# Four-layer graph mixer: LSTM, graph attention, masked attention, spectral mixing

A Trainium2 kernel in raw Bass, and a series of changes to it. Each change is traced through the code, then its result is given.

The kernel carries 64 batch items through four residual mixers, with the running values kept in `X` and LayerNorm statistics in `stat`. The engines run separate programs in one `nc.Block()` and are ordered only by semaphores; a `Chain` makes VectorE wait for an instruction of its own. Items go in groups of four whose scratch tiles alternate between `T[0]` and `T[1]` by `g % 2`, while TensorE products pass through the eight PSUM banks. One-off products of the loaded inputs pass through `bank[2]` to `bank[6]`, counted by `pre_pe` when written and by `pre_sb` when copied out. A matrix chain counted by `wy_sb` and `wy_ps` runs between the first mixer and the attention loop over `SLOTS`, and each finished group leaves by a DMA behind `r_out`.

## The inputs

The reference program's inputs, by name, type and shape:

~~~text
x: float32 [64, 128, 128]
adj: float32 [128, 128]
L0_gnn_Wg0: float32 [128, 128]
L0_gnn_bg0: float32 [128]
L0_gnn_Wg1: float32 [128, 128]
L0_gnn_bg1: float32 [128]
L0_gnn_Wih: float32 [4, 512, 128]
L0_gnn_Whh: float32 [4, 512, 128]
L0_gnn_bih: float32 [4, 512]
L0_gnn_bhh: float32 [4, 512]
L1_gnn_W: float32 [128, 128]
L1_gnn_a: float32 [256, 1]
L2_gnn_Wqkv: float32 [128, 384]
L2_gnn_Wo: float32 [128, 128]
L3_gnn_W1: float32 [128, 128]
L3_gnn_b1: float32 [128]
L3_gnn_W2: float32 [128, 128]
L3_gnn_b2: float32 [128]
~~~

## The kernel

This version passes the check below. Parts that the changes do not touch are left out, as marked.

~~~python
from contextlib import ExitStack
import numpy as np
import concourse.bass as bass
from concourse import mybir
F32 = mybir.dt.float32
BF16 = mybir.dt.bfloat16
U32 = mybir.dt.uint32
ALU = mybir.AluOpType
ACT = mybir.ActivationFunctionType
AX = mybir.AxisListType
P = 128
B = 64
D = 128
GB = 4
NG = B // GB
W4 = GB * D
SKIPS = 4
ALPHA = 0.2
NEG = -1e30
EPS = 1e-5
BATCH = {1: 4, 2: 8, 3: 8, 4: 16}
STEPS = P - 2
POINTS = (32, 64)
KB = 16
NB = P // 2 // KB
PACE = (3, 3)
def ds(a, n):
    return slice(a, a + n)
def v4(t, s, f):
    return t[:, 0:s * 2 * f].rearrange("p (s c f) -> p s c f", s=s, c=2)
class Chain:
    def __init__(self, eng, sem, base=0):
        self.eng, self.sem, self.n = eng, sem, base
    def note(self, ins):
        self.n += 1
        ins.then_inc(self.sem, 1)
        return self.n
    def __call__(self, ins):
        self.eng.wait_ge(self.sem, self.note(ins))
STATS_AT = 0
PRE_AT = 6
FINISH_AT = 8
GRAPH_AT = 10
LSTM_AT = GRAPH_AT + NG + 2
def room(window, n):
    return (3 if n < 400 else 2) if window % 3 == 0 else 1
def gates(s):
    return (0, 2, 1, 3) if s else (0, 2, 3)
class Unit:
    def __init__(self, p, it, s, h):
        self.p, self.it, self.s, self.h = p, it, s, h
        self.gb, self.nw = BATCH[p], P // p
        self.n = self.gb * self.nw
        self.b0 = (2 * it + h) * self.gb
# ... lines 55 to 90 left out
UNITS = timetable()
PIECES_AT, GATES_AT, PRODUCT_AT, FINISH_UNIT_AT = {}, {}, {}, {}
# ... lines 93 to 99 left out
FIRST_MIXER_STEPS = max(STEPS, UNITS[-1].finish_at + 1)
HALVES = 2 * (NG + 1)
GAT_H, ATT_H = 0, HALVES + 2
N_HALVES = ATT_H + HALVES + 1
SLOTS = [("gat", k) for k in range(-1, NG + 1)] + [("root", 3)] + [("att", k) for k in range(-1, NG + 1)] + [("root", 4)]
def needs(slot):
    kind, k = slot
    if kind == "root":
        return (ATT_H if k == 3 else N_HALVES + 1) - 1
    h0 = GAT_H if kind == "gat" else ATT_H
    return h0 + (2 * k + 2 if k < NG else 2 * NG - 1)
def block_ends():
    ends, h = [], 0
    for ps in range(len(POINTS)):
        for b in range(NB):
            h += sum(1 for s in range(b * KB, (b + 1) * KB) if s % PACE[ps] == PACE[ps] - 1)
            ends.append(h)
        h += 2
    return ends
def slot_of_block(n):
    reach = block_ends()[n] + (0 if n % NB == NB - 1 else 2)
    return max(j for j in range(len(SLOTS)) if needs(SLOTS[j]) <= reach)
HIST_AFTER = max(j for j in range(len(SLOTS)) if needs(SLOTS[j]) <= block_ends()[NB - 1] + 2)
BLOCKS_AFTER = {}
for _n in range(len(POINTS) * NB):
    BLOCKS_AFTER.setdefault(slot_of_block(_n), []).append(_n)
def build(nc, A_, out_d):
    with ExitStack() as ctx:
        sb = lambda n, s, d=F32: ctx.enter_context(nc.sbuf_tensor(n, s, d))
        sem = lambda n: ctx.enter_context(nc.semaphore(n))
        sems = lambda names: [sem(n) for n in names.split()]
        bank = [ctx.enter_context(nc.psum_tensor(f"bank{i}", [P, 512], F32)) for i in range(8)]
        ident, ident2, low, upper, sup, ones, iota_f, limit_row = [sb(n, [P, P]) for n in "ident ident2 low upper sup ones iota_f limit_row".split()]
# ... lines 133 to 136 left out
        XI = [sb(f"XI{i}", [P, 5]) for i in range(2)]
        ST, GAM = sb("ST", [P, P, 5]), sb("GAM", [P, P])
        V = ST[:, :, 2]
# ... lines 140 to 151 left out
        minus, tiny, sq4 = sb("minus", [P, 2]), sb("tiny", [P, 2]), sb("sq4", [P, 2, 2])
        gq, msk, oneh, aF, aB, zf, zb, Z, Zn, sq, Y, U, UT = [sb(n, [P, P]) for n in "gq msk oneh aF aB zf zb Z Zn sq Y U UT".split()]
        en8, pc, qc, esg = sb("en8", [P, 8]), sb("pc", [P, 7]), sb("qc", [P, 7]), sb("esg", [P, 7])
        X, HT = sb("X", [P, B, D]), sb("HT", [P, NG, P, GB])
        adjT, wg0, wg1, w1T, w1, wo, l3w1, l3w2 = [sb(n, [P, P]) for n in "adjT wg0 wg1 w1T w1 wo l3w1 l3w2".split()]
        brow, bias0, bias1 = sb("brow", [1, 3, P]), sb("bias0", [P, P]), sb("bias1", [P, P])
        wih, whh = sb("wih", [P, SKIPS, 4, P]), sb("whh", [P, SKIPS, 4, P])
        bl, bias = sb("bl", [P, 2, SKIPS * 4]), sb("bias", [P, SKIPS * 4])
        avec, wa = sb("avec", [P, 2]), sb("wa", [P, 2])
        qkvT, mqk, wvo = sb("qkvT", [P, 3, P]), sb("mqk", [P, P]), sb("wvo", [P, P])
        l3b1, b2r, b2rep = sb("l3b1", [P, 1]), sb("b2r", [1, P]), sb("b2rep", [P, P])
        gmask, cmask = sb("gmask", [P, P]), sb("cmask", [P, P])
        stat = sb("stat", [P, B, 6])
        mean, var, dm, rootv, rstd, nbias = [sb(n, [P, B]) for n in "mean var dm rootv rstd nbias".split()]
        T = [[sb(f"T{i}{k}", [P, W4]) for k in range(6)] for i in range(2)]
        sm = [sb(f"sm{i}", [P, 16]) for i in range(2)]
        G = [sb(f"G{i}", [P, 4, 512]) for i in range(2)]
        C = [sb(f"C{i}", [P, 512]) for i in range(2)]
        H = [sb(f"H{i}", [P, 512]) for i in range(2)]
        HTf = HT[:, :, :, :].rearrange("p g t b -> p (g t b)")
        DL = [g[:, :, :].rearrange("p a b -> p (a b)") for g in G]
        PB = [HTf[:, ds(2304 * i, 2304)] for i in range(2)]
        prod = HTf[:, ds(4608, 2048)]
        c_adj, w_in = sems("c_adj w_in")
        x_in = [sem(f"x_in{k}") for k in range(4)]
        out_done = [sem("out_done0"), sem("out_done1")]
        s_pool, s_const, identb_ready = sems("s_pool s_const identb_ready")
        deg_ps, dinv_in, dinv_rt, dinv_rep, ln_r, ln_t = sems("deg_ps dinv_in dinv_rt dinv_rep ln_r ln_t")
        x_ready, a_ready, oh_ready, s_ready, gx_ready, sa_ready, root_ready, p_ready, k_ready, v3_ready, vr_ready, q_ready, wr_ready = sems(
            "x_ready a_ready oh_ready s_ready gx_ready sa_ready root_ready p_ready k_ready v3_ready vr_ready q_ready wr_ready")
        td_in, td_rep, wy_ps, wy_sb, wy_v = sems("td_in td_rep wy_ps wy_sb wy_v")
        m_ready, dl_ready, p_done, pr_ready, sgn_ready, sum_ps, hist_in, hist_ps = sems(
            "m_ready dl_ready p_done pr_ready sgn_ready sum_ps hist_in hist_ps")
        lam_rdy, lam_ps, nrm_in, nrm_rt, z_rdy, z_ps, y_rdy, u_ps, u_sb = sems("lam_rdy lam_ps nrm_in nrm_rt z_rdy z_ps y_rdy u_ps u_sb")
        ch_e, ch_r, ch_n, ch_p, tw_in, tw_done = sems("ch_e ch_r ch_n ch_p tw_in tw_done")
        stats_in, rstd_rt, ln_rdy, pre_pe, pre_sb = sems("stats_in rstd_rt ln_rdy pre_pe pre_sb")
        a_h, a_s0, a_u1, a_s1, a_b0, a_h1, a_s2, a_u2, a_s3, a_b1, a_out = [sem("a_" + n) for n in "h s0 u1 s1 b0 h1 s2 u2 s3 b1 out".split()]
        l_pe, l_act, l_ig, l_fc, l_c, l_t, l_h = [sem("l_" + n) for n in "pe act ig fc c t h".split()]
        st_T, st_x = sem("st_T"), sem("st_x")
        g_h, g_T, g_hT, g_w, g_wh, g_m, g_e, g_PT, g_pT, g_o, g_x = [sem("g_" + n) for n in "h T hT w wh m e PT pT o x".split()]
        q_h, q_T, q_hT, q_g, q_gT, q_s, q_v, q_vs, q_m, q_e, q_PT, q_pT, q_o, q_x = [sem("q_" + n) for n in "h T hT g gT s v vs m e PT pT o x".split()]
        r_h, r_s0, r_a, r_s1, r_hid, r_s2, r_o2, r_s3, r_out = [sem("r_" + n) for n in "h s0 a s1 hid s2 o2 s3 out".split()]
        blk = ctx.enter_context(nc.Block())
        def half4(t):
            return t[:, :].rearrange("p (b d) -> p b d", b=GB)
        def by_window(a, x):
            return a.rearrange("p (g w b) -> p g w b", g=x.gb // GB, b=GB)
        def at_place(x, place):
            return HT[:, ds(x.b0 // GB, x.gb // GB), place:place + (x.nw - 1) * x.p + 1:x.p, :]
        def gate_bank(k):
            return bank[2 + k % 5]
        @blk.sync
        def _(e):
            e.dma_start(adj[:, :], A_["adj"]).then_inc(c_adj, 16)
            for k in range(4):
                e.dma_start(X[:, ds(16 * k, 16), :], A_["x"][ds(16 * k, 16)].rearrange("b t d -> t b d")).then_inc(x_in[k], 16)
            for g in range(NG):
                e.wait_ge(r_out, g + 1)
                e.dma_start(out_d[ds(g * GB, GB)].rearrange("b t d -> t b d"), half4(T[g % 2][5])).then_inc(out_done[g % 2], 16)
            for s in out_done:
                e.wait_ge(s, 16 * NG // 2)
        @blk.gpsimd
        def _(e):
            e.memset(ones[:, :], 1.0).then_inc(s_pool, 1)
            e.memset(half[:, :], 0.5).then_inc(s_pool, 1)
            e.memset(minus[:, :], -0.5).then_inc(s_pool, 1)
            e.memset(tiny[:, :], 1e-30).then_inc(s_pool, 1)
            e.memset(neg_half[:, :], -0.5).then_inc(s_pool, 1)
            e.memset(ST[:, STEPS:P, :], 0.0).then_inc(s_pool, 1)
            e.memset(GAM[:, STEPS:P], 0.0).then_inc(s_pool, 1)
            e.iota(iota_f[:, :], pattern=[[1, P]], base=0, channel_multiplier=0, allow_small_or_imprecise_dtypes=True).then_inc(s_pool, 1)
            e.iota(limit[:, :], pattern=[[0, 1]], base=-P, channel_multiplier=2, allow_small_or_imprecise_dtypes=True).then_inc(s_pool, 1)
            e.iota(limit_row[:, :], pattern=[[2, P]], base=-P, channel_multiplier=0, allow_small_or_imprecise_dtypes=True).then_inc(s_pool, 1)
            e.iota(grid[:, :], pattern=[[1, POINTS[0]]], base=0, channel_multiplier=POINTS[0], allow_small_or_imprecise_dtypes=True).then_inc(s_pool, 1)
            e.wait_ge(s_pool, 11)
            for t, op, base, cm, st in ((ident, ALU.is_equal, 0, 1, -1), (low, ALU.is_gt, 0, 1, -1), (upper, ALU.is_gt, 0, -1, 1), (sup, ALU.is_equal, -1, -1, 1)):
                e.affine_select(out=t[:, :], in_=ones[:, :], compare_op=op, fill=0.0, base=base, pattern=[[st, P]], channel_multiplier=cm).then_inc(s_const, 1)
            e.wait_ge(s_const, 4)
            e.tensor_copy(out=identb[:, :], in_=ident[:, :]).then_inc(identb_ready, 1)
            e.tensor_copy(out=XI[0][:, 2:3], in_=ident[:, 1:2]).then_inc(oh_ready, 1)
            e.tensor_tensor(out=ident2[:, :], in0=ident[:, :], in1=ident[:, :], op=ALU.add).then_inc(s_const, 1)
            e.tensor_copy(out=low12[:, :, 0], in_=low[:, :]).then_inc(s_const, 1)
            e.tensor_tensor(out=low12[:, :, 1], in0=low[:, :], in1=low[:, :], op=ALU.add).then_inc(s_const, 1)
            e.wait_ge(dinv_in, 1)
            e.tensor_tensor(out=col["root"][:, :], in0=col["inv"][:, :], in1=half[:, :], op=ALU.pow).then_inc(dinv_rt, 1)
            e.wait_ge(dinv_rep, 1)
            for i in range(STEPS):
                e.wait_ge(sa_ready, i + 1)
                e.tensor_tensor(out=col["root"][:, :], in0=sa[:, 0:1], in1=neg_half[:, :], op=ALU.pow).then_inc(root_ready, 1)
                if i < STEPS - 1:
                    e.wait_ge(gx_ready, i)
                    e.wait_ge(p_ready, i)
                    e.tensor_copy(out=XI[(i + 1) % 2][:, 2:3], in_=ident[:, ds(i + 2, 1)]).then_inc(oh_ready, 1)
            for ps, f in enumerate(POINTS):
                def table(b):
                    n = ps * NB + b
                    if b == 0:
                        e.wait_ge(m_ready, ps + 1)
                    if n >= 2:
                        e.wait_ge(p_done, n - 1)
                    e.tensor_tensor(out=v4(DL[n % 2], KB, f), in0=M[:, 0:f].unsqueeze(1).unsqueeze(1).to_broadcast([P, KB, 2, f]),
                                    in1=d2[:, ds(b * KB, KB), :].unsqueeze(3).to_broadcast([P, KB, 2, f]), op=ALU.subtract).then_inc(dl_ready, 1)
                table(0)
                for b in range(NB):
# ... lines 256 to 269 left out
            TP = lambda o, a, b, op: e.tensor_tensor(out=o, in0=a, in1=b, op=op)
# ... lines 271 to 294 left out
        def _(e):
            for t, src in ((adjT, "adjT"), (wg0, "Wg0"), (wg1, "Wg1"), (w1T, "W1T"), (w1, "W1"), (wo, "Wo"), (l3w1, "L3W1"), (l3w2, "L3W2")):
                e.dma_start(t[:, :], A_[src]).then_inc(w_in, 16)
            e.dma_start(qkvT[:, :, :], A_["WqkvT"].rearrange("(j k) c -> k j c", j=3)).then_inc(w_in, 16)
            e.dma_start(brow[0:1, 0, :], A_["bg0"].rearrange("(a n) -> a n", a=1)).then_inc(w_in, 16)
            e.dma_start(brow[0:1, 1, :], A_["bg1"].rearrange("(a n) -> a n", a=1)).then_inc(w_in, 16)
            e.dma_start(b2r[0:1, :], A_["b2"].rearrange("(a n) -> a n", a=1)).then_inc(w_in, 16)
            e.dma_start(l3b1[:, 0:1], A_["b1"].rearrange("(n a) -> n a", a=1)).then_inc(w_in, 16)
            e.dma_start(avec[:, :], A_["aT"]).then_inc(w_in, 16)
            e.dma_start(wih[:, :, :, :], A_["WihT"].rearrange("s h (g o) -> h s g o", g=4)).then_inc(w_in, 16)
            e.dma_start(whh[:, :, :, :], A_["WhhT"].rearrange("s h (g o) -> h s g o", g=4)).then_inc(w_in, 16)
            e.dma_start(bl[:, 0, :], A_["bihT"]).then_inc(w_in, 16)
            e.dma_start(bl[:, 1, :], A_["bhhT"]).then_inc(w_in, 16)
            def ln(g, done):
                for b in range(g * GB, (g + 1) * GB):
                    i = e.activation(T[g % 2][0][:, ds(b % GB * D, D)], X[:, b, :], ACT.Relu, bias=nbias[:, b:b + 1], scale=rstd[:, b:b + 1])
                i.then_inc(done, 1)
            def copy(dst, src, done):
                e.copy(out=dst[:, :], in_=src[:, :]).then_inc(done, 1)
            def root(n):
                e.wait_ge(stats_in, n)
                e.activation(rootv[:, :], var[:, :], ACT.Sqrt).then_inc(rstd_rt, 1)
            for i in range(FIRST_MIXER_STEPS):
                if i == FINISH_AT:
                    root(1)
                    e.wait_ge(ln_rdy, 1)
                    ln(0, a_h)
                g = i - GRAPH_AT
                if 0 <= g - 1 < NG:
                    e.wait_ge(a_b0, g)
                    e.activation(T[(g - 1) % 2][2][:, :], T[(g - 1) % 2][5][:, :], ACT.Relu).then_inc(a_h1, 1)
                if 0 <= g < NG:
                    e.wait_ge(a_s0, g + 1)
                    copy(T[g % 2][1], bank[2], a_u1)
                if 0 <= g < NG - 1:
                    ln(g + 1, a_h)
                if 0 <= g - 1 < NG:
                    e.wait_ge(a_s2, g)
                    copy(T[(g - 1) % 2][3], bank[4], a_u2)
                if 0 <= g - 2 < NG:
                    e.wait_ge(a_b1, g - 1)
# ... lines 336 to 343 left out
                for w in range(3 * i, 3 * i + 3):
                    for x, q in GATES_AT.get(w, []):
                        gate, k, n = gates(x.s)[q], x.k0 + q, x.n
                        if x.index >= 2 and q == 0:
                            e.wait_ge(l_h, x.index - 1)
                        e.wait_ge(l_pe, k + 1)
                        e.activation(G[x.h][:, gate, 0:n], gate_bank(k)[:, 0:n], ACT.Tanh if gate == 2 else ACT.Sigmoid,
                                     bias=bias[:, 4 * (x.p - 1) + gate:4 * (x.p - 1) + gate + 1]).then_inc(l_act, 1)
            root(2)
            e.wait_ge(ln_rdy, 2)
            for j, (kind, k) in enumerate(SLOTS):
# ... lines 355 to 357 left out
                else:
# ... lines 359 to 361 left out
                    if 0 <= g < NG:
                        e.wait_ge(ms, g + 1)
                        for b in range(GB):
                            i = e.activation(T[g % 2][4][:, ds(b * P, P)], T[g % 2][3][:, ds(b * P, P)], ACT.Exp,
                                             bias=sm[g % 2][:, 4 + b:5 + b], accum_out=sm[g % 2][:, 8 + b:9 + b])
                        i.then_inc(es, 1)
                    if nx < NG:
                        ln(nx, hs)
                    if 0 <= g < NG:
                        e.wait_ge(PTs, g + 1)
                        copy(T[g % 2][5], bank[3 * (g % 2) + 2], pTs)
                    if nx < NG:
                        e.wait_ge(Ts, nx + 1)
                        copy(T[nx % 2][1], bank[3 * (nx % 2)], hTs)
                        e.wait_ge(ws, nx + 1)
                        copy(T[nx % 2][2], bank[3 * (nx % 2) + 1], whs)
                for n in BLOCKS_AFTER.get(j, []):
                    ps, b = divmod(n, NB)
# ... lines 380 to 384 left out
            for it in range(NG // 2):
# ... lines 386 to 391 left out
                for g in pair:
                    e.wait_ge(r_s1, g + 1)
                    e.activation(T[g % 2][2][:, :], bank[4 * (g % 2) + 1][:, :], ACT.Relu, bias=l3b1[:, 0:1]).then_inc(r_hid, 1)
        @blk.tensor
        def _(e):
            bc = lambda v: v.to_broadcast([P, P])
            mm = lambda out, l, r, start=True, stop=True: e.matmul(out, l, r, start=start, stop=stop)
            def each(dst, lhs, rhs):
                for b in range(GB):
                    i = mm(dst[:, ds(b * P, P)], lhs(b), rhs(b))
                return i
            def turn(dst, src):
                for b in range(GB):
                    i = e.transpose(dst[:, ds(b * P, P)], src[:, ds(b * P, P)], ident[:, :])
                return i
# ... lines 407 to 414 left out
            e.transpose(bank[0][:, 0:P], Ln[:, :], ident[:, :]).then_inc(ln_t, 1)
            def one_off():
                e.wait_ge(w_in, 16 * 18)
                mm(bank[2][0:1, 0:P], ones[:, 0:1], adjT[:, :]).then_inc(pre_pe, 1)
                mm(bank[3][:, 0:2], w1T[:, :], avec[:, :]).then_inc(pre_pe, 1)
                mm(bank[4][:, 0:P], qkvT[:, 0, :], qkvT[:, 1, :]).then_inc(pre_pe, 1)
                mm(bank[5][:, 0:P], qkvT[:, 2, :], wo[:, :]).then_inc(pre_pe, 1)
                mm(bank[6][:, 0:P], ones[0:1, :], b2r[0:1, :]).then_inc(pre_pe, 1)
            def one_off_biases():
                e.wait_ge(pre_sb, 5)
                mm(bank[3][:, ds(P, P)], brow[0:1, 2, :], brow[0:1, 0, :]).then_inc(pre_pe, 1)
                mm(bank[4][:, ds(P, P)], brow[0:1, 1, :], brow[0:1, 2, :]).then_inc(pre_pe, 1)
            def window(w):
                i, place = divmod(w, 3)
# ... lines 429 to 433 left out
                if place == 0 and 0 <= g < NG:
                    if g == 0:
                        e.wait_ge(pre_sb, 7)
                    e.wait_ge(a_h, g + 1)
                    each(bank[2], part(T[g % 2][0]), whole(adjT)).then_inc(a_s0, 1)
# ... lines 439 to 451 left out
                for x, q, state in PIECES_AT.get(w, []):
                    gate, k, n, h = gates(x.s)[q], x.k0 + q, x.n, x.h
                    o = gate_bank(k)[:, 0:n]
                    if not state:
                        if k == 0:
                            e.wait_ge(a_out, NG)
                        if q == 0 and x.needs is not None:
                            e.wait_ge(l_h, x.needs + 1)
                        if k >= 5:
# ... lines 461 to 495 left out
            def residual_turns(k):
                for g in range(3 * k, min(3 * k + 3, NG)):
                    if g >= 4:
                        e.wait_ge(st_x, g - 3)
                    for b in range(GB):
                        t = e.transpose(bank[4 + g % 4][:, ds(b * P, P)], HT[:, g, :, b], ident[:, :])
                    t.then_inc(st_T, 1)
            residual_turns(0)
            e.wait_ge(wy_sb, 4)
            e.transpose(bank[2][:, 0:P], Nm[:, :], ident[:, :]).then_inc(wy_ps, 1)
            for k in range(6):
                e.wait_ge(wy_sb, 6 + 3 * k)
                mm(bank[0][:, 0:P], NT[:, :], Nm[:, :]).then_inc(wy_ps, 1)
                mm(bank[1][:, 0:P], Nm[:, :], NT[:, :]).then_inc(wy_ps, 1)
                if k < 5:
                    residual_turns(k + 1)
                e.wait_ge(wy_sb, 8 + 3 * k)
                mm(bank[2][:, 0:P], Nm[:, :], XT[:, :]).then_inc(wy_ps, 1)
            e.wait_ge(wy_sb, 25)
            mm(bank[0][:, 0:P], TT_[:, :], VT[:, :]).then_inc(wy_ps, 1)
            e.wait_ge(wy_sb, 26)
            mm(bank[1][:, 0:P], D_[:, :], VT[:, :]).then_inc(wy_ps, 1)
            e.wait_ge(wy_sb, 27)
            e.wait_ge(identb_ready, 1)
            for j, (kind, k) in enumerate(SLOTS):
                if kind != "root":
                    es, PTs, hs, Ts, pTs, whs, os_ = ((g_e, g_PT, g_h, g_T, g_pT, g_wh, g_o) if kind == "gat" else
                                                      (q_e, q_PT, q_h, q_T, q_pT, q_vs, q_o))
                    g, nx = k - 1, k + 1
                    t, bk = T[g % 2], bank[3 * (g % 2):]
                    if 0 <= g < NG:
                        e.wait_ge(es, g + 1)
                        turn(bk[2], t[4]).then_inc(PTs, 1)
                    if nx < NG:
                        e.wait_ge(hs, nx + 1)
                        turn(bk[0], t[0]).then_inc(Ts, 1)
                    if 0 <= g < NG:
                        e.wait_ge(pTs, g + 1)
                        e.wait_ge(whs, g + 1)
                        each(bk[1], part(t[5]), part(t[2] if kind == "gat" else H[g % 2])).then_inc(os_, 1)
                    if nx < NG and kind == "gat":
                        e.wait_ge(g_hT, nx + 1)
                        if nx >= 2:
                            e.wait_ge(g_x, nx - 1)
                        each(bk[1], part(t[1]), whole(w1))
                        for b in range(GB):
                            mm(bk[0][:, b:b + 1], t[1][:, ds(b * P, P)], wa[:, 0:1])
                        mm(bk[2][:, :], bc(wa[:, 1:2]), t[1][:, :]).then_inc(g_w, 1)
                    elif nx < NG:
                        e.wait_ge(q_hT, nx + 1)
                        if nx >= 2:
                            e.wait_ge(q_x, nx - 1)
                        mm(bk[1][:, :], mqk[:, :], t[1][:, :]).then_inc(q_g, 1)
                        each(bk[0], part(t[1]), whole(wvo)).then_inc(q_v, 1)
                        e.wait_ge(q_gT, nx + 1)
                        each(bk[2], part(t[2]), part(t[1])).then_inc(q_s, 1)
                for n in BLOCKS_AFTER.get(j, []):
# ... lines 553 to 555 left out
                    for q in range(chunks):
                        i = mm(bank[7][:, :], identb[:, :], sg[n % 2][:, ds(512 * q, 512)], start=(b == 0 and q == 0), stop=(b == NB - 1 and q == chunks - 1))
                    i.then_inc(sum_ps, 1)
                if j == HIST_AFTER:
# ... lines 560 to 586 left out
        def _(e):
            c = lambda n: col[n][:, :]
            TT = lambda o, a, b, op: e.tensor_tensor(out=o, in0=a, in1=b, op=op)
            STT = lambda o, a, s, b, o0, o1: e.scalar_tensor_tensor(out=o, in0=a, scalar=s, in1=b, op0=o0, op1=o1)
            TS = lambda o, a, s1, s2, o0, o1=None: e.tensor_scalar(o, a, s1, s2, o0, *([o1] if o1 else []))
            link = Chain(e, ch_e)
            net = Chain(e, ch_n)
            def rows(b):
                return e.bn_stats(out=stat[:, b, :], in_=X[:, b, :])
            def stats_1():
                net(TT(mean[:, :], stat[:, :, 1], stat[:, :, 4], ALU.add))
                net(TT(dm[:, :], stat[:, :, 1], stat[:, :, 4], ALU.subtract))
                net(TT(var[:, :], stat[:, :, 2], stat[:, :, 5], ALU.add))
                net(TS(var[:, :], var[:, :], 1.0 / D, EPS, ALU.mult, ALU.add))
                net(TT(dm[:, :], dm[:, :], dm[:, :], ALU.mult))
                net(STT(var[:, :], dm[:, :], 0.25, var[:, :], ALU.mult, ALU.add))
                e.reciprocal(out=var[:, :], in_=var[:, :]).then_inc(stats_in, 1)
            def stats_2(n):
                e.wait_ge(rstd_rt, n)
                net(e.reciprocal(out=dm[:, :], in_=rootv[:, :]))
                net(TT(dm[:, :], dm[:, :], var[:, :], ALU.mult))
                net(TT(dm[:, :], dm[:, :], rootv[:, :], ALU.add))
                net(TS(rstd[:, :], dm[:, :], 0.5, None, ALU.mult))
                STT(nbias[:, :], mean[:, :], -0.5, rstd[:, :], ALU.mult, ALU.mult).then_inc(ln_rdy, 1)
            def one_off():
                net(TS(gmask[:, :], adj[:, :], 0.0, NEG, ALU.is_equal, ALU.mult))
                net(TS(cmask[:, :], upper[:, :], NEG, None, ALU.mult))
                net(TT(sq[:, :], ones[:, :], upper[:, :], ALU.subtract))
                net(TT(sq[:, :], sq[:, :], adj[:, :], ALU.mult))
                net(TT(cmask[:, :], cmask[:, :], sq[:, :], ALU.add))
                e.wait_ge(w_in, 16 * 18)
                net(TT(bias[:, :], bl[:, 0, :], bl[:, 1, :], ALU.add))
                e.wait_ge(pre_pe, 5)
                e.tensor_copy(out=brow[0:1, 2, :], in_=bank[2][0:1, 0:P]).then_inc(pre_sb, 1)
                e.tensor_copy(out=wa[:, :], in_=bank[3][:, 0:2]).then_inc(pre_sb, 1)
                e.tensor_copy(out=mqk[:, :], in_=bank[4][:, 0:P]).then_inc(pre_sb, 1)
                e.tensor_copy(out=wvo[:, :], in_=bank[5][:, 0:P]).then_inc(pre_sb, 1)
                e.tensor_copy(out=b2rep[:, :], in_=bank[6][:, 0:P]).then_inc(pre_sb, 1)
            def one_off_biases():
                e.wait_ge(pre_pe, 7)
                e.tensor_copy(out=bias0[:, :], in_=bank[3][:, ds(P, P)]).then_inc(pre_sb, 1)
                e.tensor_copy(out=bias1[:, :], in_=bank[4][:, ds(P, P)]).then_inc(pre_sb, 1)
            def first_mixer(i, place):
                g = i - GRAPH_AT
                j = i - STATS_AT
                if 0 <= j < 8:
                    e.wait_ge(x_in[j // 2], 16)
                    for b in range(8 * j + (0, 4, 6)[place], 8 * j + (4, 6, 8)[place]):
                        r = rows(b)
                    net(r)
                if place == 0 and i == PRE_AT + 1:
                    one_off()
                if place == 0 and i == PRE_AT + 3:
                    one_off_biases()
                if place == 0 and i == FINISH_AT:
                    stats_1()
                if place == 2 and i == FINISH_AT:
                    stats_2(1)
                if place == 0 and 0 <= g - 1 < NG:
                    e.wait_ge(a_s1, g)
                    TT(half4(T[(g - 1) % 2][5]), half4(bank[3]), bias0[:, :].unsqueeze(1).to_broadcast([P, GB, P]), ALU.add).then_inc(a_b0, 1)
                if place == 2 and 0 <= g - 2 < NG:
                    e.wait_ge(a_s3, g - 1)
                    TT(half4(T[g % 2][4]), half4(bank[5]), bias1[:, :].unsqueeze(1).to_broadcast([P, GB, P]), ALU.add).then_inc(a_b1, 1)
                if place == 2:
                    for x in PRODUCT_AT.get(i, []):
                        u, h, n = x.index, x.h, x.n
                        e.wait_ge(l_act, x.k0 + 2)
                        if u >= 2:
                            e.wait_ge(l_h, u - 1)
                        TT((T[h][2] if x.s else C[h])[:, 0:n], G[h][:, 0, 0:n], G[h][:, 2, 0:n], ALU.mult).then_inc(l_ig, 1)
                        if x.s:
                            e.wait_ge(l_act, x.k0 + 3)
                            TT(T[h][4][:, 0:n], G[h][:, 1, 0:n], C[h][:, 0:n], ALU.mult).then_inc(l_fc, 1)
                if i in FINISH_UNIT_AT:
                    x = FINISH_UNIT_AT[i]
                    u, h, n = x.index, x.h, x.n
                    if place == 0 and x.s:
                        e.wait_ge(l_fc, x.c)
                        e.wait_ge(l_ig, u + 1)
                        TT(C[h][:, 0:n], T[h][4][:, 0:n], T[h][2][:, 0:n], ALU.add).then_inc(l_c, 1)
                    if place == 1:
                        e.wait_ge(l_t, u + 1)
                        o = by_window(H[h][:, 0:n], x) if x.s < x.p - 1 else at_place(x, x.p - 1)
                        TT(o, by_window(G[h][:, 3, 0:n], x), by_window(T[h][3][:, 0:n], x), ALU.mult).then_inc(l_h, 1)
            def residual(g):
                e.wait_ge(st_T, g + 1)
                xg = X[:, ds(g * GB, GB), :]
                TT(xg, half4(bank[4 + g % 4]), xg, ALU.add).then_inc(st_x, 1)
                e.wait_ge(st_x, g + 1)
                for b in range(g * GB, (g + 1) * GB):
                    r = rows(b)
                net(r)
            def add_output(g, es, os_, xs):
                m, bk = sm[g % 2], bank[3 * (g % 2):]
                e.wait_ge(es, g + 1)
                net(e.reciprocal(out=m[:, 12:16], in_=m[:, 8:12]))
                e.wait_ge(os_, g + 1)
                for b in range(GB):
                    xb = X[:, g * GB + b, :]
                    i = STT(xb, bk[1][:, ds(b * P, P)], m[:, 12 + b:13 + b], xb, ALU.mult, ALU.add)
                i.then_inc(xs, 1)
                e.wait_ge(xs, g + 1)
                for b in range(g * GB, (g + 1) * GB):
                    r = rows(b)
                net(r)
            def gat_scores(g):
                t, bk, m = T[g % 2], bank[3 * (g % 2):], sm[g % 2]
                e.wait_ge(g_w, g + 1)
                net(e.tensor_copy(out=m[:, 0:GB], in_=bk[0][:, 0:GB]))
                for b in range(GB):
                    i = STT(t[3][:, ds(b * P, P)], bk[2][:, ds(b * P, P)], m[:, b:b + 1], gmask[:, :], ALU.add, ALU.add)
                net(i)
                net(STT(t[3][:, :], t[3][:, :], ALPHA, t[3][:, :], ALU.mult, ALU.max))
                e.tensor_reduce(out=m[:, 4:8], in_=half4(t[3]), axis=AX.X, op=ALU.max, negate=True).then_inc(g_m, 1)
            def att_scores(g):
                t, bk, m = T[g % 2], bank[3 * (g % 2):], sm[g % 2]
                e.wait_ge(q_v, g + 1)
                e.tensor_copy(out=H[g % 2][:, :], in_=bk[0][:, :]).then_inc(q_vs, 1)
                e.wait_ge(q_s, g + 1)
                net(STT(half4(t[3]), half4(bk[2]), float(D) ** -0.5, cmask[:, :].unsqueeze(1).to_broadcast([P, GB, P]), ALU.mult, ALU.add))
                e.tensor_reduce(out=m[:, 4:8], in_=half4(t[3]), axis=AX.X, op=ALU.max, negate=True).then_inc(q_m, 1)
# ... lines 709 to 788 left out
                    e.wait_ge(wr_ready, i + 1)
                    STT(A[:, rest], bank[7][:, rest], v3, A1[:, rest], ALU.mult, ALU.add).then_inc(a_ready, 1)
                    e.wait_ge(a_ready, i + 2)
            TT(W01[:, 0:P], A[:, :], ident[:, :], ALU.mult).then_inc(td_in, 1)
            TT(W01[:, P:2 * P], A[:, :], sup[:, :], ALU.mult).then_inc(td_in, 1)
            e.wait_ge(td_rep, 1)
            link.note(e.memset(de[:, 2 * P:2 * P + 1], 0.0))
            link(e.tensor_copy(out=de[:, 0:2 * P], in_=bank[3][:, 0:2 * P]))
            d, ee = de[:, 0:P], de[:, P + 1:2 * P + 1]
            w = Chain(e, wy_sb)
            w(TT(A1[:, :], GAM[:, :], ident[:, :], ALU.mult))
            w(e.reduce_sum(out=c("gcol"), in_=A1[:, :], axis=AX.X))
            e.wait_ge(wy_ps, 2)
            w(e.tensor_copy(out=VT[:, :], in_=bank[1][:, 0:P]))
            w(STT(Nm[:, :], bank[0][:, 0:P], c("gcol"), upper[:, :], ALU.mult, ALU.mult))
            residual(0)
            e.wait_ge(wy_ps, 3)
            w(e.tensor_copy(out=NT[:, :], in_=bank[2][:, 0:P]))
            w(TT(XT[:, :], ident[:, :], NT[:, :], ALU.subtract))
            for k in range(6):
                g = 3 * k + 1
                if g < NG:
                    residual(g)
                e.wait_ge(wy_ps, 3 + 3 * k + 2)
                w(e.tensor_copy(out=Nm[:, :], in_=bank[0][:, 0:P]))
                w(e.tensor_copy(out=NT[:, :], in_=bank[1][:, 0:P]))
                for g in (3 * k + 2, 3 * k + 3):
                    if g < NG:
                        residual(g)
                e.wait_ge(wy_ps, 3 + 3 * k + 3)
                w(TT(XT[:, :], bank[2][:, 0:P], XT[:, :], ALU.add))
# ... lines 820 to 1000 left out
            for it in range(NG // 2):
                pair = (2 * it, 2 * it + 1)
                for g in pair:
                    e.wait_ge(r_s2, g + 1)
                    TT(half4(T[g % 2][3]), half4(bank[4 * (g % 2) + 2]), b2rep[:, :].unsqueeze(1).to_broadcast([P, GB, P]), ALU.add).then_inc(r_o2, 1)
                for g in pair:
                    e.wait_ge(r_s3, g + 1)
                    if g >= 2:
                        e.wait_ge(out_done[g % 2], 16 * (g // 2))
                    TT(half4(T[g % 2][5]), half4(bank[4 * (g % 2) + 3]), X[:, ds(g * GB, GB), :], ALU.add).then_inc(r_out, 1)
def kernel(x, adj, L0_gnn_Wg0, L0_gnn_bg0, L0_gnn_Wg1, L0_gnn_bg1, L0_gnn_Wih, L0_gnn_Whh, L0_gnn_bih, L0_gnn_bhh,
           L1_gnn_W, L1_gnn_a, L2_gnn_Wqkv, L2_gnn_Wo, L3_gnn_W1, L3_gnn_b1, L3_gnn_W2, L3_gnn_b2):
# ... lines 1013 to 1026 left out
    A_ = {n: nc.dram_tensor(f"in_{n}", a.shape, F32, kind="ExternalInput").ap() for n, a in arrays.items()}
    out_d = nc.dram_tensor("out_x", (B, P, D), F32, kind="ExternalOutput").ap()
# ... lines 1029 to 1032 left out
~~~

## The check

Each version is built for the chip and then run in the instruction-level simulator with its race detector on. The run must end, and the outputs must be finite and agree with the reference within bounds. A version can fail by a data race (a PSUM bank conflict among them), a semaphore race, a deadlock, NaN or inf, wrong values, a read of memory that it has not written, or a refusal by the build. The simulator fills memory that was never written with NaN and refuses most reads of bytes that still belong to an earlier tile.

## Change 1, to the kernel above

This one passes the check and is taken as given; later changes start from it.

~~~diff
--- before.py
+++ after.py
@@ -185,6 +185,7 @@
         lam_rdy, lam_ps, nrm_in, nrm_rt, z_rdy, z_ps, y_rdy, u_ps, u_sb = sems("lam_rdy lam_ps nrm_in nrm_rt z_rdy z_ps y_rdy u_ps u_sb")
         ch_e, ch_r, ch_n, ch_p, tw_in, tw_done = sems("ch_e ch_r ch_n ch_p tw_in tw_done")
         stats_in, rstd_rt, ln_rdy, pre_pe, pre_sb = sems("stats_in rstd_rt ln_rdy pre_pe pre_sb")
+        st_zero, st_mean, st_copy, st_act, mask_rdy = sems("st_zero st_mean st_copy st_act mask_rdy")
         a_h, a_s0, a_u1, a_s1, a_b0, a_h1, a_s2, a_u2, a_s3, a_b1, a_out = [sem("a_" + n) for n in "h s0 u1 s1 b0 h1 s2 u2 s3 b1 out".split()]
         l_pe, l_act, l_ig, l_fc, l_c, l_t, l_h = [sem("l_" + n) for n in "pe act ig fc c t h".split()]
         st_T, st_x = sem("st_T"), sem("st_x")
@@ -217,6 +218,7 @@
             e.memset(minus[:, :], -0.5).then_inc(s_pool, 1)
             e.memset(tiny[:, :], 1e-30).then_inc(s_pool, 1)
             e.memset(neg_half[:, :], -0.5).then_inc(s_pool, 1)
+            e.memset(stat[:, :, :], 0.0).then_inc(st_zero, 1)
             e.memset(ST[:, STEPS:P, :], 0.0).then_inc(s_pool, 1)
             e.memset(GAM[:, STEPS:P], 0.0).then_inc(s_pool, 1)
             e.iota(iota_f[:, :], pattern=[[1, P]], base=0, channel_multiplier=0, allow_small_or_imprecise_dtypes=True).then_inc(s_pool, 1)
@@ -314,6 +316,29 @@
             def root(n):
                 e.wait_ge(stats_in, n)
                 e.activation(rootv[:, :], var[:, :], ACT.Sqrt).then_inc(rstd_rt, 1)
+            e.wait_ge(st_zero, 1)
+            for k in range(4):
+                e.wait_ge(x_in[k], 16)
+                if k >= 2:
+                    e.wait_ge(st_act, k - 1)
+                mine = [b for b in range(16 * k, 16 * k + 16) if b % 8 >= 4]
+                for b in mine:
+                    e.activation(T[k % 2][b % 16 // 8][:, ds(b % GB * D, D)], X[:, b, :], ACT.Copy, scale=1.0 / D, accum_out=stat[:, b, 1:2]).then_inc(st_mean, 1)
+                e.wait_ge(st_mean, 8 * (k + 1))
+                pairs = stat[:, ds(16 * k, 16), :].rearrange("p (c h) f -> p c h f", h=8)[:, :, 4:8, :]
+                e.copy(out=pairs[:, :, :, 4], in_=pairs[:, :, :, 1]).then_inc(st_copy, 1)
+                for b in mine:
+                    i = e.activation(T[k % 2][2 + b % 16 // 8][:, ds(b % GB * D, D)], X[:, b, :], ACT.Square, bias=stat[:, b, 1:2], scale=-1.0, accum_out=stat[:, b, 2:3])
+                i.then_inc(st_act, 1)
+            e.wait_ge(pre_pe, 5)
+            e.copy(out=brow[0:1, 2, :], in_=bank[2][0:1, 0:P]).then_inc(pre_sb, 1)
+            e.copy(out=wa[:, :], in_=bank[3][:, 0:2]).then_inc(pre_sb, 1)
+            e.copy(out=mqk[:, :], in_=bank[4][:, 0:P]).then_inc(pre_sb, 1)
+            e.copy(out=wvo[:, :], in_=bank[5][:, 0:P]).then_inc(pre_sb, 1)
+            e.copy(out=b2rep[:, :], in_=bank[6][:, 0:P]).then_inc(pre_sb, 1)
+            e.wait_ge(pre_pe, 7)
+            e.copy(out=bias0[:, :], in_=bank[3][:, ds(P, P)]).then_inc(pre_sb, 1)
+            e.copy(out=bias1[:, :], in_=bank[4][:, ds(P, P)]).then_inc(pre_sb, 1)
             for i in range(FIRST_MIXER_STEPS):
                 if i == FINISH_AT:
                     root(1)
@@ -517,6 +542,7 @@
             mm(bank[1][:, 0:P], D_[:, :], VT[:, :]).then_inc(wy_ps, 1)
             e.wait_ge(wy_sb, 27)
             e.wait_ge(identb_ready, 1)
+            e.wait_ge(mask_rdy, 1)
             for j, (kind, k) in enumerate(SLOTS):
                 if kind != "root":
                     es, PTs, hs, Ts, pTs, whs, os_ = ((g_e, g_PT, g_h, g_T, g_pT, g_wh, g_o) if kind == "gat" else
@@ -608,37 +634,28 @@
                 net(TT(dm[:, :], dm[:, :], rootv[:, :], ALU.add))
                 net(TS(rstd[:, :], dm[:, :], 0.5, None, ALU.mult))
                 STT(nbias[:, :], mean[:, :], -0.5, rstd[:, :], ALU.mult, ALU.mult).then_inc(ln_rdy, 1)
-            def one_off():
+            def masks():
                 net(TS(gmask[:, :], adj[:, :], 0.0, NEG, ALU.is_equal, ALU.mult))
                 net(TS(cmask[:, :], upper[:, :], NEG, None, ALU.mult))
                 net(TT(sq[:, :], ones[:, :], upper[:, :], ALU.subtract))
                 net(TT(sq[:, :], sq[:, :], adj[:, :], ALU.mult))
-                net(TT(cmask[:, :], cmask[:, :], sq[:, :], ALU.add))
-                e.wait_ge(w_in, 16 * 18)
-                net(TT(bias[:, :], bl[:, 0, :], bl[:, 1, :], ALU.add))
-                e.wait_ge(pre_pe, 5)
-                e.tensor_copy(out=brow[0:1, 2, :], in_=bank[2][0:1, 0:P]).then_inc(pre_sb, 1)
-                e.tensor_copy(out=wa[:, :], in_=bank[3][:, 0:2]).then_inc(pre_sb, 1)
-                e.tensor_copy(out=mqk[:, :], in_=bank[4][:, 0:P]).then_inc(pre_sb, 1)
-                e.tensor_copy(out=wvo[:, :], in_=bank[5][:, 0:P]).then_inc(pre_sb, 1)
-                e.tensor_copy(out=b2rep[:, :], in_=bank[6][:, 0:P]).then_inc(pre_sb, 1)
-            def one_off_biases():
-                e.wait_ge(pre_pe, 7)
-                e.tensor_copy(out=bias0[:, :], in_=bank[3][:, ds(P, P)]).then_inc(pre_sb, 1)
-                e.tensor_copy(out=bias1[:, :], in_=bank[4][:, ds(P, P)]).then_inc(pre_sb, 1)
+                TT(cmask[:, :], cmask[:, :], sq[:, :], ALU.add).then_inc(mask_rdy, 1)
             def first_mixer(i, place):
                 g = i - GRAPH_AT
                 j = i - STATS_AT
                 if 0 <= j < 8:
                     e.wait_ge(x_in[j // 2], 16)
-                    for b in range(8 * j + (0, 4, 6)[place], 8 * j + (4, 6, 8)[place]):
+                    if j == 0 and place == 0:
+                        e.wait_ge(st_zero, 1)
+                    for b in range(8 * j + (0, 2, 3)[place], 8 * j + (2, 3, 4)[place]):
                         r = rows(b)
                     net(r)
                 if place == 0 and i == PRE_AT + 1:
-                    one_off()
-                if place == 0 and i == PRE_AT + 3:
-                    one_off_biases()
+                    e.wait_ge(w_in, 16 * 18)
+                    net(TT(bias[:, :], bl[:, 0, :], bl[:, 1, :], ALU.add))
                 if place == 0 and i == FINISH_AT:
+                    e.wait_ge(st_copy, 4)
+                    e.wait_ge(st_act, 4)
                     stats_1()
                 if place == 2 and i == FINISH_AT:
                     stats_2(1)
@@ -801,6 +818,7 @@
             e.wait_ge(wy_ps, 2)
             w(e.tensor_copy(out=VT[:, :], in_=bank[1][:, 0:P]))
             w(STT(Nm[:, :], bank[0][:, 0:P], c("gcol"), upper[:, :], ALU.mult, ALU.mult))
+            masks()
             residual(0)
             e.wait_ge(wy_ps, 3)
             w(e.tensor_copy(out=NT[:, :], in_=bank[2][:, 0:P]))
~~~

## Change 2, on top of change 1

~~~diff
--- before.py
+++ after.py
@@ -328,12 +328,12 @@
                 pairs = stat[:, ds(16 * k, 16), :].rearrange("p (c h) f -> p c h f", h=8)[:, :, 4:8, :]
                 e.copy(out=pairs[:, :, :, 4], in_=pairs[:, :, :, 1]).then_inc(st_copy, 1)
                 for b in mine:
-                    i = e.activation(T[k % 2][2 + b % 16 // 8][:, ds(b % GB * D, D)], X[:, b, :], ACT.Square, bias=stat[:, b, 1:2], scale=-1.0, accum_out=stat[:, b, 2:3])
+                    i = e.activation(T[1][0][:, ds(b % GB * D, D)], X[:, b, :], ACT.Square, bias=stat[:, b, 1:2], scale=-1.0, accum_out=stat[:, b, 2:3])
                 i.then_inc(st_act, 1)
             e.wait_ge(pre_pe, 5)
             e.copy(out=brow[0:1, 2, :], in_=bank[2][0:1, 0:P]).then_inc(pre_sb, 1)
             e.copy(out=wa[:, :], in_=bank[3][:, 0:2]).then_inc(pre_sb, 1)
-            e.copy(out=mqk[:, :], in_=bank[4][:, 0:P]).then_inc(pre_sb, 1)
+            e.activation(mqk[:, :], bank[4][:, 0:P], ACT.Copy, scale=float(D) ** -0.5).then_inc(pre_sb, 1)
             e.copy(out=wvo[:, :], in_=bank[5][:, 0:P]).then_inc(pre_sb, 1)
             e.copy(out=b2rep[:, :], in_=bank[6][:, 0:P]).then_inc(pre_sb, 1)
             e.wait_ge(pre_pe, 7)
~~~

The change sends the discarded output of every `ACT.Square` pass to `T[1][0]` and multiplies `mqk` by `float(D) ** -0.5` as it leaves `bank[4]`. Two things are to be checked: whether all writes to `T[1][0]` that overlap are ordered by a semaphore wait, and whether the scores that `att_scores` forms from `mqk` carry the factor `float(D) ** -0.5` exactly once.

For k = 0, `mine` holds eight rows, 4 to 7 and 12 to 15. Every `ACT.Square` now writes columns `ds(b % GB * D, D)` of `T[1][0]`, and `b % GB` takes four values, so rows 4 and 12 both write columns 0 to 127. ScalarE's last wait before these passes is `e.wait_ge(st_mean, 8 * (k + 1))`, which covers the `ACT.Copy` passes only, and `st_act` is raised by the eighth square. The Trainium skill's ScalarE page says back-to-back ACTIVATEs overlap, so queue order is no wait. Row 12's write is unordered against row 4's: a data race. The wanted sums go to separate `stat` columns, so on a chip this overlap alone would spoil no number.

`att_scores` is unchanged and still multiplies `half4(bk[2])` by `float(D) ** -0.5`. With `mqk` scaled as well, the factor enters twice, 1/128 in all, and the scores are wrong. That second fault is met later, because the scaled copy stands behind the whole statistics loop in ScalarE's program.

Verdict: it fails with a data race.

Result: the version failed with a data race.

~~~text
RaceCondition: Single-core race (core 0)
WRITE(T10) without proper synchronization with prior op WRITE(T10) which is Activation instruction #28, but this WRITE is only synchronized with Activation instructions through #26.
Prior Instruction I-1542 : ACT Activation out=[dt.float32@T10_set:[[512, 128], [1, 128]], dt.float32@stat_set+26:[[384, 128], [1, 1]]] in=[dt.float32@X_set+512:[[8192, 128], [1, 128]], dt.float32@stat_set+25:[[384, 128], [1, 1]], -1, 0] func=ActivationFunctionType.Square 
Current Instruction I-1546 : ACT Activation out=[dt.float32@T10_set:[[512, 128], [1, 128]], dt.float32@stat_set+74:[[384, 128], [1, 1]]] in=[dt.float32@X_set+1536:[[8192, 128], [1, 128]], dt.float32@stat_set+73:[[384, 128], [1, 1]], -1, 0] func=ActivationFunctionType.Square 
~~~

## Change 3, on top of change 1

~~~diff
--- before.py
+++ after.py
@@ -542,7 +542,6 @@
             mm(bank[1][:, 0:P], D_[:, :], VT[:, :]).then_inc(wy_ps, 1)
             e.wait_ge(wy_sb, 27)
             e.wait_ge(identb_ready, 1)
-            e.wait_ge(mask_rdy, 1)
             for j, (kind, k) in enumerate(SLOTS):
                 if kind != "root":
                     es, PTs, hs, Ts, pTs, whs, os_ = ((g_e, g_PT, g_h, g_T, g_pT, g_wh, g_o) if kind == "gat" else
~~~

The change removes TensorE's wait on `mask_rdy` before the loop over `SLOTS`, leaving the increment in `masks()` without a waiter. Two things are to be checked: whether the last write of `cmask` in `masks()` is ordered before the reads in `att_scores` by some other wait, and whether that instruction's read of `sq` is ordered before the next write of `sq`.

`masks()` ends with the write of `cmask` on VectorE, issued when `w` has counted `wy_sb` to 4. The next `w` call, the copy into `NT`, raises it to 5, and VectorE waits for that. The Trainium skill's PSUM page calls the VectorE queue strict FIFO, so count 5 lies behind the `cmask` write. `att_scores` waits for `q_s`, which TensorE raises only past `e.wait_ge(wy_sb, 27)`. Its reads of `cmask`, on VectorE itself, therefore follow the write.

The same instruction reads `sq`, so that read too is finished once VectorE has waited for count 5, and a later VectorE write of `sq` comes behind it. For a write by another engine, the removed line could give order only through TensorE. TensorE has by then passed `wy_sb` 27, and the printed counts 5 to 24 are raised by VectorE instructions behind `masks()`. Every order the removed wait gave is still given, and all other waits stand as in the passing version it starts from. Dropping a wait parks no engine; `mask_rdy` merely ends at 1.

Verdict: it passes the check.

Result: the version passed the check.

## Change 4, on top of change 1

~~~diff
--- before.py
+++ after.py
@@ -639,7 +639,19 @@
                 net(TS(cmask[:, :], upper[:, :], NEG, None, ALU.mult))
                 net(TT(sq[:, :], ones[:, :], upper[:, :], ALU.subtract))
                 net(TT(sq[:, :], sq[:, :], adj[:, :], ALU.mult))
-                TT(cmask[:, :], cmask[:, :], sq[:, :], ALU.add).then_inc(mask_rdy, 1)
+                net(TT(cmask[:, :], cmask[:, :], sq[:, :], ALU.add))
+                e.wait_ge(w_in, 16 * 18)
+                net(TT(bias[:, :], bl[:, 0, :], bl[:, 1, :], ALU.add))
+                e.wait_ge(pre_pe, 5)
+                e.tensor_copy(out=brow[0:1, 2, :], in_=bank[2][0:1, 0:P]).then_inc(pre_sb, 1)
+                e.tensor_copy(out=wa[:, :], in_=bank[3][:, 0:2]).then_inc(pre_sb, 1)
+                e.tensor_copy(out=mqk[:, :], in_=bank[4][:, 0:P]).then_inc(pre_sb, 1)
+                e.tensor_copy(out=wvo[:, :], in_=bank[5][:, 0:P]).then_inc(pre_sb, 1)
+                e.tensor_copy(out=b2rep[:, :], in_=bank[6][:, 0:P]).then_inc(pre_sb, 1)
+            def one_off_biases():
+                e.wait_ge(pre_pe, 7)
+                e.tensor_copy(out=bias0[:, :], in_=bank[3][:, ds(P, P)]).then_inc(pre_sb, 1)
+                e.tensor_copy(out=bias1[:, :], in_=bank[4][:, ds(P, P)]).then_inc(pre_sb, 1)
             def first_mixer(i, place):
                 g = i - GRAPH_AT
                 j = i - STATS_AT
~~~

The change replaces the last instruction of `masks()` with a chained one followed by the `bias` sum and five VectorE copies counted by `pre_sb`, and defines `one_off_biases` on VectorE. Two things are to be checked: whether an instruction still raises `mask_rdy` to the 1 that TensorE awaits, and whether `bank[2]` to `bank[6]` still hold the one-off products when `masks()` copies them.

The last write of `cmask` is now `net(TT(cmask[:, :], cmask[:, :], sq[:, :], ALU.add))`, which raises `ch_n`. `mask_rdy` stays 0, so TensorE's `e.wait_ge(mask_rdy, 1)` could never pass. That wait stands behind `e.wait_ge(wy_sb, 27)`, however, and `wy_sb` is only 4 when VectorE enters `masks()`; another fault is met first.

ScalarE passed `pre_pe` 7 before `root(1)`, so `e.wait_ge(pre_pe, 5)` holds nothing here. By now `bank[2]` has been rewritten by the group products behind `a_s0`. Count 4 also releases TensorE's `e.transpose(bank[2][:, 0:P], Nm[:, :], ident[:, :])`, which writes partitions 0 to 127 while VectorE's copy into `brow[0:1, 2, :]` reads partition 0 of the same bank. VectorE has waited only for `wy_ps` 2; the transpose raises it to 3, awaited after `masks()` and `residual(0)`. Nothing orders the two accesses. The Trainium skill's PSUM page says the hardware does not arbitrate such a pair in one bank and quadrant and raises a collision error: a race on `bank[2]`.

Verdict: it fails with a data race.

Result: the version failed with a data race.

~~~text
PsumBankConflict: PSUM bank conflict (core 0): DVE READ(bank2) and the earlier PE WRITE(bank2) both use PSUM bank 2, partitions 0-31, and nothing orders them: the earlier instruction is PE instruction #1260 and engine DVE is only synchronized with PE instructions through #1247. Two engines may not access one 2048-byte PSUM bank within the same 32-partition quadrant at the same time, reads included and whether or not their bytes overlap (here partitions 0-127 on PE and 0-0 on DVE): the bank is one single-ported RAM per partition and the hardware does not arbitrate. On trn2 the NEFF runs to completion and NRT reports TRAINIUM_NC_ERROR_TYPE_PSUM_COLLISION (NRT_EXEC_COMPLETED_WITH_ERR, code 1004), a colliding read can return corrupted data and a colliding Activation or DVE write is mostly dropped; measured for every pairing of a PE write, an Activation read or write and a DVE read or write in one block, clean across quadrants and across banks. Order the two with a semaphore wait, or put them on different banks. (neuron-cc's scheduler fences such pairs, in a pass concourse does not run; Tile serializes the accesses to each PSUM bank.)
[cut]
~~~
